# A change to a kernel

A Trainium2 kernel in raw Bass. Each change is traced through the code before it is run; then its result is given, and at the end why.

## The inputs

From the reference program:

~~~python
kernel_name = 'mk_xattn_ffn_d4_seqx_r8_77b4ba'
~~~

The reference program's inputs, by name, type and shape:

~~~text
x: float32 [16, 64, 512]
ctx_4096: float32 [16, 64, 512]
mask_1x1xSxS2_ff0: float32 [1, 1, 64, 64]
L0_xattn_Wq: float32 [64, 64]
L0_xattn_bq: float32 [64]
L0_xattn_Wk: float32 [64, 64]
L0_xattn_bk: float32 [64]
L0_xattn_Wv: float32 [64, 64]
L0_xattn_bv: float32 [64]
L0_xattn_Wo: float32 [64, 64]
L0_xattn_bo: float32 [64]
L0_ffn_A: float32 [8, 16, 512]
L0_ffn_B: float32 [8, 512, 16]
L0_ffn_Wr: float32 [8, 512]
L0_ffn_br: float32 [8]
L1_xattn_Wq: float32 [1536, 512]
L1_xattn_Wk: float32 [384, 512]
L1_xattn_Wv: float32 [384, 512]
L1_xattn_Wo: float32 [512, 1536]
L1_ffn_A: float32 [4, 16, 512]
L1_ffn_B: float32 [4, 512, 16]
L1_ffn_Wr: float32 [4, 512]
L2_xattn_q_proj_w: float32 [4096, 512]
L2_xattn_k_proj_w: float32 [1024, 512]
L2_xattn_v_proj_w: float32 [1024, 512]
L2_xattn_o_proj_w: float32 [512, 4096]
L2_xattn_q_norm_w: float32 [128]
L2_xattn_k_norm_w: float32 [128]
L2_ffn_W_base: float32 [512, 512]
L2_ffn_b_base: float32 [512]
L2_ffn_W_router: float32 [8, 512]
L2_ffn_b_router: float32 [8]
L2_ffn_lora_A: float32 [8, 512, 16]
L2_ffn_lora_B: float32 [8, 16, 512]
L3_xattn_Wq: float32 [512, 4096]
L3_xattn_Wk: float32 [512, 1024]
L3_xattn_Wv: float32 [512, 1024]
L3_xattn_Wo: float32 [4096, 512]
L3_xattn_q_norm_w: float32 [128]
L3_xattn_k_norm_w: float32 [128]
L3_ffn_weight_packed: int32 [4096, 32]
L3_ffn_weight_scales: float32 [4096]
L3_ffn_weight_zeros: float32 [4096]
L3_ffn_bias: float32 [512]
~~~

## The kernel

This version passes the check below. Parts that the changes do not touch are left out, as marked.

~~~python
from contextlib import ExitStack
import numpy as np
import concourse.bass as bass
from concourse import mybir
ALU = mybir.AluOpType
ACT = mybir.ActivationFunctionType
AX = mybir.AxisListType
F32 = mybir.dt.float32
F32R = mybir.dt.float32r
I32 = mybir.dt.int32
P = 128
D = 512
KD = D // P
B, S = 16, 64
T = B * S // P
HG = 4
# ... lines 17 to 22 left out
START = 4
QC = 4 * P + 2 * P
CHUNKS = 6
# ... lines 26 to 29 left out
        self.slot0, self.n0, self.c0 = slot0, n0, c0
# ... lines 31 to 33 left out
        self.end = n0 + self.steps
        self.cols = HG * d + 2 * d
class Experts:
    def __init__(self, experts, rank, dense, slot, c0):
        self.e, self.r, self.dense, self.slot, self.c0 = experts, rank, dense, slot, c0
        self.er = experts * rank
        self.cols = self.er + experts
def build(nc, a):
    L1 = Attention(4, 96, 2, None, False, 1, START, 8)
    L2 = Attention(8, 128, 1, 1e-5, True, 0, L1.end, L1.c0 + CHUNKS * 4 + 4)
    L3 = Attention(8, 128, 2, 1e-6, False, 1, L2.end, L2.c0 + CHUNKS * 8 + 4)
    F0 = Experts(8, 16, False, 0, 0)
    F1 = Experts(4, 16, False, 1, L1.c0 + CHUNKS * 4)
    F2 = Experts(8, 16, True, 0, L2.c0 + CHUNKS * 8)
# ... lines 48 to 52 left out
    with ExitStack() as ctx:
# ... lines 54 to 58 left out
        X, o = at("x", [P, T, D], F32, base)
# ... lines 60 to 74 left out
        ident, o = at("ident", [P, P], F32, o)
# ... lines 76 to 104 left out
        qT, o = at("qT", [P, HG * P], F32, o)
        kT, o = at("kT", [P, 2 * P], F32, o)
# ... lines 107 to 118 left out
        lr, o = at("low_logits", [P, T, 136], F32, work)
# ... lines 120 to 134 left out
        wdq, o = at("w_dequant", [P, 4, 8, 32, 2], F32, o)
# ... lines 136 to 183 left out
        ps = {}
        for name in ("q", "kv", "qT", "kT", "s", "pT", "oT", "y"):
            ps[name] = ctx.enter_context(nc.psum_tensor("ps_" + name, [P, 512], F32))
        sems = {}
        def sem(name):
            if name not in sems:
                sems[name] = ctx.enter_context(nc.semaphore(name))
            return sems[name]
        STEP = {
            "pe": ["kv_mm", "q_mm", "qkT_mm", "s_mm", "pT_mm", "av_mm", "y_mm"],
            "act": ["v_hi", "qT_ev", "exp", "pT_hi", "oT_hi", "squared"],
            "dve": ["v_lo", "hat", "hat_k", "kT_ev", "smax", "ssub", "ssum", "srec", "prob", "pT_lo", "oT_lo", "x_add", "sumsq", "meansq"],
            "pool": ["rnorm"],
        }
        block = ctx.enter_context(nc.Block())
        def prime(eng, who):
            for name in STEP[who]:
                eng.sem_inc(sem(name), START)
        def tile_of(H, k, t, s):
# ... lines 203 to 208 stand in the diff
        def _(sp):
            sp.dma_start(w0[:, :, :], a["w0"]).then_inc(sem("w0_in"), 16)
            sp.dma_start(b0[:, :], a["b0"]).then_inc(sem("b0_in"), 16)
            for h in range(T // 2):
                sp.dma_start(ctxn[:, 2 * h:2 * h + 2, :], a["ctx"][2 * h * P:2 * (h + 1) * P, :].rearrange("(t p) d -> p t d", p=P))\
                    .then_inc(sem(f"ctx_in{h}"), 16)
            sp.dma_start(E0[:, :, :], a["head_sum"]).then_inc(sem("e_in"), 16)
            sp.dma_start(ETs[:, :, :], a["head_spread"]).then_inc(sem("e_in"), 16)
            sp.dma_start(ident[:, :], a["ident"]).then_inc(sem("small_in"), 16)
# ... lines 218 to 226 left out
            def load(c, k, src):
                if not isinstance(k, int) or k >= 2:
                    sp.wait_ge(sem("w_lo"), k - 1)
                rows, n = src.shape[0], src.shape[1]
                sp.dma_start(stage[c % 2][0:rows, 0:n], src).then_inc(sem(f"stage{c % 2}"), 16)
            def load_experts(f, src):
                for c in range(KD):
                    load(c, f.c0 + c, src[c])
# ... lines 235 to 250 left out
            sp.wait_ge(sem("x_add"), L1.end)
            sp.dma_start(Bf[0:F1.er, :], a["f1_b"]).then_inc(sem("ff_in"), 16)
# ... lines 253 to 255 left out
            sp.wait_ge(sem("x_add"), L2.end)
# ... lines 257 to 261 left out
            sp.wait_ge(sem("y_mm"), L3.end - T)
            sp.dma_start(packed[:, :, :], a["packed"].rearrange("(t p) c -> p t c", p=P)).then_inc(sem("pk_in"), 16)
            for t in range(T):
                sp.wait_ge(sem("dense_add"), T + t + 1)
                sp.dma_start(a["out"][t * P:(t + 1) * P, :], X[:, t, :]).then_inc(sem("out"), 16)
            sp.wait_ge(sem("out"), 16 * T)
        @block.tensor
        def _(pe):
# ... lines 270 to 275 left out
            def passes(out, groups):
                n = len(groups)
                for k, (sh, sl, mh, ml) in enumerate(groups):
                    pe.matmul(out, sh, mh, start=(k == 0), stop=False)
                    pe.matmul(out, sh, ml, start=False, stop=False)
                    last = pe.matmul(out, sl, mh, start=False, stop=(k == n - 1))
                return last
            def norm_T(phase, t):
                pe.wait_ge(sem("ln_xn"), phase * T + t + 1)
                if t >= 2:
                    pe.wait_ge(sem("ln_lo"), (phase - 1) * T + t - 1)
                bank = norm_bank(phase, t)
                for k in range(KD):
                    last = pe.transpose(bank[:, k * P:(k + 1) * P], xn[t % 2][:, k * P:(k + 1) * P], ident[:, :])
                last.then_inc(sem("ln_T"), 1)
            def windowed_attention():
# ... lines 292 to 314 left out
                def odd(w, h, m):
                    bank = ps[("y", "oT")[h]]
# ... lines 317 to 366 left out
                def out(t):
                    pe.wait_ge(sem("o_l0"), t + 3)
                    pe.wait_ge(sem("x_l0"), t + 1)
                    pe.matmul(ps["oT"][:, :], w0[:, 3, :], o0[:, :], start=True, stop=True).then_inc(sem("y_l0"), 1)
                pe.wait_ge(sem("e_cast"), 3)
                weight_sum()
                with pe.Fori(0, T // 2) as i:
                    for h in range(2):
                        t = i * 2 + h
                        pe.wait_ge(sem("spread_of"), t + 1)
                        for u in range(W0):
                            spread(t, h, u)
                            if u in SUM_AT:
                                windowsum(t, h, SUM_AT.index(u))
                            elif u + W0 in SUM_AT and h == 1:
                                windowsum(t - 1, 0, SUM_AT.index(u + W0))
                            elif u + W0 in SUM_AT:
                                with pe.If(i > 0):
                                    windowsum(t - 1, 1, SUM_AT.index(u + W0))
                            if u == W0 - 2:
                                rec_spread(t, h)
                            if u == 11 and h == 1:
                                out(t - 1)
                            elif u == 11:
                                with pe.If(i > 0):
                                    out(t - 1)
# ... lines 393 to 399 stand in the diff
                else:
                    wh, wl, cols, n_dense = WQh[f.slot], WQl[f.slot], f.cols, 0
                off = D if f is None or f.dense else 0
                products = lambda t, c: [(tile_of(HTh, k, t, 1), tile_of(HTl, k, t, 1), wh[:, k, c], wl[:, k, c])
                                         for k in range(KD)]
                def low_rank(t):
                    if cols:
# ... lines 407 to 413 stand in the diff
                        pe.wait_ge(sem("ln_lo"), (phase - 1) * T + t + 1)
                        if t >= 2:
# ... lines 416 to 422 stand in the diff
                        last = pe.transpose(ps[("qT", "kT")[h]][0:f.er, j * P:j * P + P],
                                            gated[:, 4 * h + j, 0:f.er], ident[:, :])
                    last.then_inc(sem("gT_mm"), 1)
                def expand(t):
                    pe.wait_ge(sem("gT_ev"), 2 * index + 1 + t // 4)
                    if t >= 2:
# ... lines 429 to 447 stand in the diff
                    norm_T(phase, t + 2)
                dense(4)
                dense(5)
                if f is not None:
                    gates_T(0)
                low_rank(6)
                low_rank(7)
                dense(6)
                dense(7)
                if f is None:
                    return
                pe.wait_ge(sem("ff_in"), 16 * (index + 1))
                if f.dense:
                    pe.wait_ge(sem("dense_add"), T)
                for t in range(4):
                    expand(t)
# ... lines 464 to 470 stand in the diff
                        pe.wait_ge(sem("w_lo"), g * CHUNKS + (l.c0 + KD))
                    pe.wait_ge(sem("ln_lo"), (phase - 1) * T + t + 1)
                    pe.wait_ge(sem("v_lo"), n)
                    pe.wait_ge(sem("hat_k"), n)
                    for j in range(l.tiles):
# ... lines 476 to 479 left out
                        last = passes(ps["kv"][:, j * 2 * d:(j + 1) * 2 * d],
                                      [(st_(HTh, k), st_(HTl, k), WQh[slot][:, k, HG * d:cols],
                                        WQl[slot][:, k, HG * d:cols]) for k in range(KD)])
                    last.then_inc(sem("kv_mm"), 1)
                    pe.wait_ge(sem("hat"), n)
                    passes(ps["q"][:, 0:HG * d],
                           [(tile_of(HTh, k, t, 1), tile_of(HTl, k, t, 1),
                             WQh[slot][:, k, 0:HG * d], WQl[slot][:, k, 0:HG * d])
                            for k in range(KD)]).then_inc(sem("q_mm"), 1)
                def transpose_qk(n):
                    pe.wait_ge(sem("hat"), n + 1)
                    pe.wait_ge(sem("qT_ev"), n)
                    pe.wait_ge(sem("kT_ev"), n)
                    hat = qkh_of(n)
                    for h in range(HG):
                        pe.transpose(ps["qT"][0:d, h * P:(h + 1) * P], hat[:, h * d:(h + 1) * d], ident[:, :])
                    for j in range(l.tiles):
                        last = pe.transpose(ps["kT"][0:d, j * P:(j + 1) * P],
                                            hat[:, (HG + j) * d:(HG + j + 1) * d], ident[:, :])
                    last.then_inc(sem("qkT_mm"), 1)
                def scores(n):
                    pe.wait_ge(sem("qT_ev"), n + 1)
                    pe.wait_ge(sem("kT_ev"), n + 1)
                    pe.wait_ge(sem("ssub"), n)
                    for hp in range(2):
                        for b in range(NB):
                            c = (hp * NB + b) * l.keys
                            last = pe.matmul(ps["s"][:, c:c + l.keys], qT[0:d, (b * 2 + hp) * P:(b * 2 + hp + 1) * P],
                                             kT[0:d, b * l.keys:(b + 1) * l.keys], start=True, stop=True)
                    last.then_inc(sem("s_mm"), 1)
                def transpose_p(n):
                    pe.wait_ge(sem("prob"), n + 1)
                    pe.wait_ge(sem("pT_lo"), n)
                    if l.tiles == 2:
                        for b in range(NB):
                            for hp in range(2):
                                c = (hp * NB + b) * P
                                last = pe.transpose(ps["pT"][:, (b * 2 + hp) * P:(b * 2 + hp + 1) * P],
                                                    sc[:, c:c + P], ident[:, :])
                    else:
                        for hp in range(2):
                            last = pe.transpose(ps["pT"][:, hp * P:(hp + 1) * P], sc[:, hp * P:(hp + 1) * P],
                                                ident[:, :])
                    last.then_inc(sem("pT_mm"), 1)
                def values(n, v):
                    pe.wait_ge(sem("pT_lo"), n + 1)
                    pe.wait_ge(sem("v_lo"), n + 1)
                    pe.wait_ge(sem("oT_lo"), n)
                    if l.tiles == 2:
                        for b in range(NB):
                            c = slice(b * 2 * P, (b + 1) * 2 * P)
                            last = passes(ps["oT"][0:d, c], [(vh[v][:, b * d:(b + 1) * d], vl[v][:, b * d:(b + 1) * d],
                                                              pTh[:, c], pTl[:, c])])
                    else:
                        last = passes(ps["oT"][0:d, :], [(vh[v][:, 0:d], vl[v][:, 0:d], pTh[:, :], pTl[:, :])])
                    last.then_inc(sem("av_mm"), 1)
                def project_out(n, t, slot, g):
                    if t == 0:
                        pe.wait_ge(sem("w_lo"), g * CHUNKS + (l.c0 + CHUNKS))
                    pe.wait_ge(sem("oT_lo"), n + 1)
                    pe.wait_ge(sem("x_add"), n)
                    passes(ps["y"][:, :], [(oTh[0:d, h * P:(h + 1) * P], oTl[0:d, h * P:(h + 1) * P], WOh[slot][0:d, h, :], WOl[slot][0:d, h, :])
                                           for h in range(HG)]).then_inc(sem("y_mm"), 1)
                slots = [(l.slot0 + h) % 2 for h in range(2)]
                n0 = l.n0
                qkh_of = lambda n: qkh[parity[0]]
                parity = [0]
# ... lines 547 to 557 stand in the diff
                last_i = l.groups // 2 - 1
# ... lines 559 to 613 stand in the diff
            prime(act, "act")
            act.sem_inc(sem("dots_ev"), 2)
            act.sem_inc(sem("rspread_ev"), 1)
            for h in range(T // 2):
                act.dma_start(X[:, 2 * h:2 * h + 2, :], a["x"][2 * h * P:2 * (h + 1) * P, :].rearrange("(t p) d -> p t d", p=P))\
                    .then_inc(sem(f"x_in{h}"), 16)
            def copy(out, in_):
                return act.activation(out, in_, ACT.Copy)
            def cut_hi(c, k, out, rows, n, src_view=None):
# ... lines 623 to 629 left out
                copy(out, src).then_inc(sem("w_hi"), 1)
            def cut_experts(f, only=None):
                n = f.cols + (D if f.dense else 0)
                for c in range(KD) if only is None else (only,):
                    cut_hi(c, f.c0 + c, WQh[f.slot][:, c, 0:n], P, n)
            def cut_chunk(l, c, slot, g=None):
                if g is None:
                    k = l.c0 + c
                else:
                    k = g * (8 * CHUNKS) + 16 * ((l.c0 + c) // 2 + 1)
                if c < KD:
# ... lines 641 to 654 left out
            def windowed_attention():
# ... lines 656 to 666 left out
                copy(E0r[:, :, :], E0[:, :, :]).then_inc(sem("e_cast"), 1)
                def dots_out(w, h):
                    act.wait_ge(sem("odd_mm"), w * (T // 2) + (T // 2 + 4))
                    copy(row(dots, w + 1), ps[("y", "oT")[h]][:, :]).then_inc(sem("dots_ev"), 1)
                with act.Fori(0, W0 // 2) as i:
                    for h in range(2):
                        w = i * 2 + h
                        for m in range(T // 2):
                            act.wait_ge(sem("prod"), w * T + (2 * m + 2))
                            act.wait_ge(sem("odd_mm"), w * (T // 2) + (m + 1))
                            copy(proh[m][:, :], qk_prod[2 * m + 1][:, :]).then_inc(sem("prod_hi"), 1)
# ... lines 678 to 683 left out
                copy(ETr[:, :, :], ETs[:, :, :]).then_inc(sem("e_cast"), 1)
                act.wait_ge(sem("small_in"), SMALL)
                copy(ident_r[:, :], ident[:, :]).then_inc(sem("e_cast"), 1)
                act.wait_ge(sem("e_cast"), 2)
                with act.Fori(0, W0 // 2) as i:
# ... lines 689 to 693 left out
                    for h in range(2):
                        w = i * 2 + h
                        act.wait_ge(sem("e_exp"), w + 1)
                        copy(row(eh, w), row(dots, w + 1)).then_inc(sem("e_hi"), 1)
                with act.Fori(0, T // 2) as i:
                    for h in range(2):
                        t = i * 2 + h
                        act.wait_ge(sem("spread_mm"), t * W0 + W0)
                        copy(spread_of[h][:, :], row(ETr, t)).then_inc(sem("spread_of"), 1)
                        if h == 0:
                            act.wait_ge(sem("rec"), 1)
                            with act.If(i > T // 2 - 2):
                                cut_experts(F0)
                            with act.If(i < 1):
                                copy(rech[:, :], rec[:, :]).then_inc(sem("rec_hi"), 1)
                        act.wait_ge(sem("rspread_mm"), t + 1)
                        act.wait_ge(sem("o_l0"), t + 1)
                        copy(rspread[h][:, :], ps["y"][:, :]).then_inc(sem("rspread_ev"), 1)
# ... lines 712 to 719 stand in the diff
                        act.activation(z2[:, 4 * h:4 * h + 4, 0:f.e], z[:, 4 * h:4 * h + 4, 0:f.e], ACT.Exp)\
                            .then_inc(sem("gate_exp"), 1)
                def gates_T(h):
                    act.wait_ge(sem("gT_mm"), 2 * index + h + 1)
                    copy(gT[0:f.er, 4 * h:4 * h + 4, :].rearrange("p t n -> p (t n)"),
                         ps[("qT", "kT")[h]][0:f.er, :]).then_inc(sem("gT_ev"), 1)
# ... lines 726 to 728 left out
                low_rank(0)
                low_rank(1)
                norm_x(phase, 4)
                norm_x(phase, 5)
                low_rank(2)
                norm_hi(phase, 4)
                norm_hi(phase, 5)
                low_rank(3)
# ... lines 737 to 740 left out
                for t in range(4, 6):
                    low_rank(t)
                    norm_hi(phase, t + 2)
                gates_T(0)
                low_rank(6)
# ... lines 746 to 757 left out
            def attention(l, f, phase, cuts=()):
                d = l.d
                def v_and_squares(n, v):
                    act.wait_ge(sem("kv_mm"), n + 1)
                    act.wait_ge(sem("av_mm"), n - 3)
                    kv = ps["kv"][:, 0:l.tiles * 2 * d].rearrange("p (j c) -> p j c", j=l.tiles)
                    if l.norm_eps is not None:
                        act.wait_ge(sem("sumsq"), n - NORM0)
                        act.activation(sq[:, HG * d:(HG + l.tiles) * d].rearrange("p (j c) -> p j c", j=l.tiles),
                                       kv[:, :, 0:d], ACT.Square)
                    copy(vh[v][:, 0:l.tiles * d].rearrange("p (j c) -> p j c", j=l.tiles), kv[:, :, d:2 * d])\
                        .then_inc(sem("v_hi"), 1)
                    if l.norm_eps is not None:
                        act.wait_ge(sem("q_mm"), n + 1)
                        act.activation(sq[:, 0:HG * d], ps["q"][:, 0:HG * d], ACT.Square).then_inc(sem("squared"), 1)
                def qT_out(n):
                    act.wait_ge(sem("qkT_mm"), n + 1)
                    act.wait_ge(sem("s_mm"), n)
                    copy(qT[0:d, :].rearrange("p (b h q) -> p h b q", b=NB, h=HG),
                         ps["qT"][0:d, :].rearrange("p (h b q) -> p h b q", h=HG, b=NB)).then_inc(sem("qT_ev"), 1)
# ... lines 778 to 781 left out
                def pT_out(n):
                    act.wait_ge(sem("pT_mm"), n + 1)
                    act.wait_ge(sem("av_mm"), n)
                    if l.tiles == 2:
                        copy(pTh[:, :], ps["pT"][:, :]).then_inc(sem("pT_hi"), 1)
                    else:
                        for b in range(NB):
                            last = copy(pTh[b * S:(b + 1) * S, b * 2 * P:(b + 1) * 2 * P],
                                        block_of(b))
                        last.then_inc(sem("pT_hi"), 1)
                def block_of(b):
                    return ps["pT"][b * S:(b + 1) * S, 0:2 * P]
                by_head = lambda v: v[0:d, :].rearrange("p (h b q) -> p b h q", h=HG, b=NB)
                from_batch = lambda v: v[0:d, :].rearrange("p (b h q) -> p b h q", b=NB, h=HG)
                def oT_out(n):
                    act.wait_ge(sem("av_mm"), n + 1)
                    act.wait_ge(sem("y_mm"), n)
                    copy(by_head(oTh), from_batch(ps["oT"])).then_inc(sem("oT_hi"), 1)
                slots = [(l.slot0 + h) % 2 for h in range(2)]
                n0 = l.n0
                v_and_squares(n0, 0)
                norm_hi(phase, 4)
# ... lines 804 to 812 stand in the diff
                last_i = l.groups // 2 - 1
                with act.Fori(0, l.groups // 2) as i:
                    for s in range(2 * T):
                        n = i * (2 * T) + (n0 + s)
                        if s == 0:
                            with act.If(i > 0):
# ... lines 819 to 822 left out
                        if s >= 2 * T - 2:
                            with act.If(i < last_i):
                                v_and_squares(n + 2, (s + 2) % 4)
                            with act.If(i > last_i - 1):
                                for t in range(2):
                                    norm_hi(phase + 1, 2 * (s - 2 * T + 2) + t)
                        else:
                            v_and_squares(n + 2, (s + 2) % 4)
                        if s == 2 * T - 1:
                            with act.If(i < last_i):
# ... lines 833 to 880 left out
            for k in range(KD):
                act.wait_ge(sem("wdq_T"), k + 1)
                copy(WQh[1][:, k, 0:D], ps[("qT", "kT", "s", "pT")[k]][:, :]).then_inc(sem("wdq_hi"), 1)
# ... lines 884 to 890 left out
        def _(pool):
# ... lines 892 to 898 left out
            def cut_lo(c, k, out, hi, rows, n, src_view=None):
# ... lines 900 to 903 left out
                sub(out, src, hi.bitcast(F32)).then_inc(sem("w_lo"), 1)
# ... lines 905 to 916 left out
            def norm_rstd(phase, h):
# ... lines 918 to 921 left out
                pool.tensor_scalar(ve[:, tt], mv[:, tt, 1], LNEPS, None, ALU.add).then_inc(sem("ln_ve"), 1)
# ... lines 923 to 927 left out
            def attention(l, f, phase):
                def norms(n):
                    k = HG + l.tiles
                    m = n - NORM0
                    pool.wait_ge(sem("meansq"), m + 1)
                    pool.wait_ge(sem("hat"), n)
                    pool.tensor_tensor(rs[:, 0:k], ms[:, 0:k], mhalf[:, 0:k], ALU.pow).then_inc(sem("rnorm"), 1)
                slots = [(l.slot0 + h) % 2 for h in range(2)]
                if l.norm_eps is not None:
                    norms(l.n0)
                    norms(l.n0 + 1)
                last_i = l.groups // 2 - 1
                with pool.Fori(0, l.groups // 2) as i:
                    for s in range(2 * T):
                        n = i * (2 * T) + (l.n0 + s)
                        if l.norm_eps is not None:
                            if s >= 2 * T - 2:
                                with pool.If(i < last_i):
                                    norms(n + 2)
                            else:
                                norms(n + 2)
                        c = s % T - 1
                        if 0 <= c < CHUNKS:
                            slot = slots[(s // T + 1) % 2]
                            if s < T:
                                cut_chunk(l, c, slot, i * 2 + 1)
                            else:
                                with pool.If(i < last_i):
                                    cut_chunk(l, c, slot, i * 2 + 2)
                                if c < KD and f is not None:
                                    with pool.If(i > last_i - 1):
                                        cut_experts(f, (c,))
                        if s == 2 * T - 4:
                            with pool.If(i > last_i - 1):
                                norm_rstd(phase + 1, 0)
                norm_rstd(phase + 1, 1)
            def add_bias(phase, tiles):
                for t in tiles:
                    pool.wait_ge(sem("ln_xn"), phase * T + t + 1)
                    pool.tensor_tensor(X[:, t, :], X[:, t, :], bias[:, :], ALU.add).then_inc(sem("bias_add"), 1)
# ... lines 968 to 976 left out
            def pairs(first, end):
                with pool.Fori(first, end) as i:
# ... lines 979 to 985 left out
                    pool.tensor_tensor(psumd[2][:, :], psumd[2][:, :], psumd[3][:, :], ALU.add).then_inc(sem("quad"), 1)
# ... lines 987 to 1024 left out
        def _(dve):
# ... lines 1026 to 1036 left out
            def stats(t):
                dve.bn_stats(st[:, t, :], X[:, t, :]).then_inc(sem("ln_st"), 1)
# ... lines 1039 to 1042 left out
            def norm_lo(phase, t):
                dve.wait_ge(sem("ln_hi"), (phase - 1) * T + t + 1)
                sub(HTl[:, :, 2 * t:2 * t + 2, :, 1], norm_bank(phase, t)[:, :].rearrange("p (k b j) -> p k b j", k=KD, b=NB),
                    HTh[:, :, 2 * t:2 * t + 2, :, 1].bitcast(F32)).then_inc(sem("ln_lo"), 1)
            def windowed_attention():
# ... lines 1048 to 1052 left out
                def v_out(t):
                    dve.wait_ge(sem("l0_mm"), 2 * t + 2)
                    dve.tensor_scalar(V0[:, t, PAD0:PAD0 + D], ps[("q", "kv", "s", "qT", "kT", "pT")[(2 * t + 1) % 6]][:, :],
                                      b0[:, 2:3], None, ALU.add).then_inc(sem("v_ev"), 1)
# ... lines 1057 to 1111 left out
                    dve.scalar_tensor_tensor(row(X, t), ps["oT"][:, :], b0[:, 3:4], row(X, t), ALU.add, ALU.add)\
                        .then_inc(sem("x_l0"), 1)
                def stats_l0(t):
                    dve.wait_ge(sem("x_l0"), t + 2)
                    dve.bn_stats(row(st, t), row(X, t)).then_inc(sem("ln_st"), 1)
                with dve.Fori(0, T // 2) as i:
                    for h in range(2):
                        t = i * 2 + h
                        for u in range(W0):
# ... lines 1121 to 1127 left out
                            if u == 6 and h == 0:
                                with dve.If(i < 1):
                                    dve.wait_ge(sem("e_sum"), 1)
                                    dve.reciprocal(rec[:, :], ps["oT"][:, :]).then_inc(sem("rec"), 1)
# ... lines 1132 to 1138 left out
            def gating(f, index, h, meanwhile=lambda: None):
                e = f.e
                tt = slice(4 * h, 4 * h + 4)
                dve.wait_ge(sem("lr_ev"), index * T + 4 * h + 4)
# ... lines 1143 to 1161 left out
                elif index == 1:
# ... lines 1163 to 1169 left out
                    link(dve.tensor_tensor(pv, pv, qv, ALU.add))
                    link(dve.tensor_reduce(wv, pv, AX.X, ALU.add))
# ... lines 1172 to 1174 left out
                    link(dve.tensor_reduce(s1, ev, AX.X, ALU.add))
                    link(dve.reciprocal(t1, s1))
                    link(dve.scalar_tensor_tensor(gv, ev, 4.0, over_e(zt), ALU.mult, ALU.mult))
                else:
                    link(dve.tensor_tensor(pv, as_j(zv), as_e(zv), ALU.subtract))
                    link(dve.tensor_scalar(pv, pv, 0.0, None, ALU.max))
                    link(dve.tensor_reduce(wv, pv, AX.X, ALU.add))
                    link(dve.tensor_scalar(wv, wv, 1.0, None, ALU.is_lt))
                    dve.tensor_reduce(r1, wv, AX.X, ALU.add)
                    link(dve.tensor_tensor(ev, wv, zv, ALU.mult))
                    link(dve.tensor_reduce(s1, ev, AX.X, ALU.add))
                    link(dve.reciprocal(t1, r1))
                    link(dve.scalar_tensor_tensor(s1, s1, -1.0, t1, ALU.add, ALU.mult))
                    link(dve.tensor_tensor(ev, zv, over_e(zs), ALU.subtract))
                    link(dve.tensor_scalar(gv, ev, 0.0, None, ALU.max))
                dve.tensor_tensor(gated[:, tt, 0:f.er].rearrange("p t (e r) -> p t e r", e=e),
                                  lr[:, tt, 0:f.er].rearrange("p t (e r) -> p t e r", e=e),
                                  gv.unsqueeze(3).to_broadcast([P, 4, e, f.r]), ALU.mult).then_inc(sem("gated"), 1)
            def dense_add(n_dense, tiles):
# ... lines 1194 to 1200 stand in the diff
                dense = (lambda *tiles: dense_add(0, tiles)) if f.dense else (lambda *tiles: None)
                def x_update(t):
                    dve.wait_ge(sem("ff_mm"), index * T + t + 1)
                    dve.tensor_tensor(X[:, t, :], X[:, t, :], ps[("oT", "y")[t % 2]][:, :], ALU.add)\
                        .then_inc(sem("x_ff"), 1)
                def x_stats(t):
                    dve.wait_ge(sem("x_ff"), index * T + t + 1)
                    stats(t)
                def first_two():
                    x_update(0)
                    x_update(1)
                norm_lo(phase, 4)
                norm_lo(phase, 5)
                gating(f, index, 0)
                dense(0, 1, 2, 3)
                norm_lo(phase, 6)
                norm_lo(phase, 7)
                dense(4, 5)
                if f.dense:
                    gating(f, index, 1)
                    dense(6, 7)
                    dve.wait_ge(sem("dense_add"), T)
                    first_two()
                else:
                    gating(f, index, 1, first_two)
                x_update(2)
                x_stats(0)
                x_update(3)
                x_stats(1)
                x_stats(2)
                x_stats(3)
                mean_var(phase + 1, 0)
                x_update(4)
                x_update(5)
                x_stats(4)
                x_update(6)
                x_stats(5)
                x_update(7)
                x_stats(6)
                x_stats(7)
                mean_var(phase + 1, 1)
                for t in range(4):
                    norm_lo(phase + 1, t)
            def attention(l, norm_w, phase, dequantise=None):
                d, keys = l.d, l.keys
                nq = HG + l.tiles
                def v_rest(n, v):
                    dve.wait_ge(sem("v_hi"), n + 1)
                    kv = ps["kv"][:, 0:l.tiles * 2 * d].rearrange("p (j c) -> p j c", j=l.tiles)
                    sub(vl[v][:, 0:l.tiles * d].rearrange("p (j c) -> p j c", j=l.tiles), kv[:, :, d:2 * d],
                        vh[v][:, 0:l.tiles * d].rearrange("p (j c) -> p j c", j=l.tiles).bitcast(F32))\
                        .then_inc(sem("v_lo"), 1)
# ... lines 1253 to 1263 left out
                def hats(n, p):
# ... lines 1265 to 1269 left out
                    if l.norm_eps is None:
                        dve.tensor_copy(k_out, kv).then_inc(sem("hat_k"), 1)
                        dve.tensor_copy(qkh[p][:, 0:HG * d], ps["q"][:, 0:HG * d]).then_inc(sem("hat"), 1)
                    else:
# ... lines 1274 to 1276 left out
                        dve.tensor_tensor(qkh[p][:, 0:HG * d].rearrange("p (h c) -> p h c", h=HG),
                                          ps["q"][:, 0:HG * d].rearrange("p (h c) -> p h c", h=HG),
                                          rs[:, 0:HG].unsqueeze(2).to_broadcast([P, HG, d]), ALU.mult)\
                            .then_inc(sem("hat"), 1)
                def kT_out(n):
                    dve.wait_ge(sem("qkT_mm"), n + 1)
                    dve.wait_ge(sem("s_mm"), n)
                    src = ps["kT"][0:d, 0:l.tiles * P]
                    if norm_w is None:
                        dve.tensor_copy(kT[0:d, 0:l.tiles * P], src).then_inc(sem("kT_ev"), 1)
                    else:
                        dve.tensor_scalar(kT[0:d, 0:l.tiles * P], src, norm_w, None, ALU.mult).then_inc(sem("kT_ev"), 1)
# ... lines 1289 to 1291 left out
                def score_rest(n):
                    dve.wait_ge(sem("s_mm"), n + 1)
                    dve.wait_ge(sem("pT_mm"), n)
                    if l.masked:
                        dve.scalar_tensor_tensor(s3, p3, l.scale, mask[:, :].unsqueeze(1).to_broadcast([P, 4, keys]),
                                                 ALU.mult, ALU.add).then_inc(sem("masked"), 1)
                        dve.wait_ge(sem("masked"), n - l.n0 + 1)
# ... lines 1299 to 1301 left out
                    dve.tensor_reduce(smx[:, :], src, AX.X, ALU.max).then_inc(sem("smax"), 1)
                    dve.wait_ge(sem("smax"), n + 1)
                    sub(s3, src, over_k(smx)).then_inc(sem("ssub"), 1)
                def probs(n):
                    dve.wait_ge(sem("exp"), n + 1)
                    dve.tensor_reduce(ssum[:, :], s3, AX.X, ALU.add).then_inc(sem("ssum"), 1)
# ... lines 1308 to 1311 left out
                def pT_rest(n):
                    dve.wait_ge(sem("pT_hi"), n + 1)
                    if l.tiles == 2:
                        sub(pTl[:, :], ps["pT"][:, :], pTh[:, :].bitcast(F32)).then_inc(sem("pT_lo"), 1)
                    else:
                        for b in range(NB):
                            c = slice(b * 2 * P, (b + 1) * 2 * P)
                            r = slice(b * S, (b + 1) * S)
                            last = sub(pTl[r, c], ps["pT"][r, 0:2 * P], pTh[r, c].bitcast(F32))
                        last.then_inc(sem("pT_lo"), 1)
                by_head = lambda v: v[0:d, :].rearrange("p (h b q) -> p b h q", h=HG, b=NB)
                from_batch = lambda v: v[0:d, :].rearrange("p (b h q) -> p b h q", b=NB, h=HG)
                def oT_rest(n):
                    dve.wait_ge(sem("oT_hi"), n + 1)
                    sub(by_head(oTl), from_batch(ps["oT"]), by_head(oTh).bitcast(F32)).then_inc(sem("oT_lo"), 1)
                def x_update(n, t):
                    dve.wait_ge(sem("y_mm"), n + 1)
                    dve.tensor_tensor(X[:, t, :], X[:, t, :], ps["y"][:, :], ALU.add).then_inc(sem("x_add"), 1)
                n0 = l.n0
                if l.tiles == 1:
                    for v in (pTh, pTl):
                        for b in range(NB):
                            dve.memset(v[b * S:(b + 1) * S, (1 - b) * 2 * P:(2 - b) * 2 * P].bitcast(F32), 0.0)
# ... lines 1335 to 1343 stand in the diff
                    for s in range(2 * T):
                        n = i * (2 * T) + (n0 + s)
                        score_rest(n)
                        if s == 0:
                            with dve.If(i > 0):
                                oT_rest(n - 1)
# ... lines 1350 to 1352 left out
                        if s >= 2 * T - 2:
                            with dve.If(i < last_i):
# ... lines 1355 to 1359 left out
                        if s == 2 * T - 1:
                            with dve.If(i < last_i):
# ... lines 1362 to 1365 left out
                        if s >= 2 * T - 2:
                            with dve.If(i < last_i):
                                hats(n + 2, s % 2)
                            with dve.If(i > last_i - 1):
                                for t in range(2):
                                    norm_lo(phase + 1, 2 * (s - 2 * T + 2) + t)
                        else:
                            hats(n + 2, s % 2)
                        if s == 0:
                            with dve.If(i > 0):
                                x_update(n - 1, T - 1)
                        else:
                            x_update(n - 1, (s - 1) % T)
                        if s > T:
                            with dve.If(i > last_i - 1):
                                dve.wait_ge(sem("x_add"), n0 + (l.groups - 2) * T + s)
# ... lines 1382 to 1389 stand in the diff
                stats(T - 1)
                mean_var(phase + 1, 1)
            def dequantise(step):
                shape = [P, 4, 8, 32]
                if step == 0:
                    dve.wait_ge(sem("pk_in"), 16)
                    dve.tensor_scalar(low4[:, :, :], packed[:, :, :], 15, None, ALU.bitwise_and).then_inc(sem("nibbles"), 1)
                elif step == 1:
                    dve.tensor_scalar(packed[:, :, :], packed[:, :, :], 4, 15, ALU.logical_shift_right, ALU.bitwise_and)\
                        .then_inc(sem("nibbles"), 1)
                elif step < 4:
                    nib = (low4, packed)[step - 2]
                    dve.wait_ge(sem("nibbles"), step - 1)
                    dve.tensor_tensor(wdq[:, :, :, :, step - 2], nib[:, :, :].rearrange("p t (g c) -> p t g c", g=8),
                                      wsc[:, :, :].unsqueeze(3).to_broadcast(shape), ALU.mult).then_inc(sem("wdq_mul"), 1)
                else:
                    dve.wait_ge(sem("wdq_mul"), step - 3)
                    w = wdq[:, :, :, :, step - 4]
                    dve.tensor_tensor(w, w, wze[:, :, :].unsqueeze(3).to_broadcast(shape), ALU.add).then_inc(sem("wdq"), 1)
            windowed_attention()
            for t in range(4):
                norm_lo(1, t)
            experts(F0, 1)
            attention(L1, None, 2)
            experts(F1, 3)
# ... lines 1415 to 1500 left out
~~~

## The check

Each version is built for the chip and then run in the instruction-level simulator with its race detector on. The run must end, and the outputs must be finite and agree with the reference within bounds. A version can fail by a data race, a semaphore race, a deadlock, NaN or inf, wrong values, a read of memory that it has not written, or a refusal by the build. The simulator fills memory that was never written with NaN and refuses most reads of bytes that still belong to an earlier tile. The race detector takes semaphore waits and drains, with what follows from them, as order. Queue order serves between TensorE's matmuls and transposes, except in the row-tile case below; on another engine it does not order a compute instruction's write after an earlier compute instruction's read, whatever the distance. It also counts as data races, when nothing orders them, two engines on one PSUM bank and 32-partition quadrant, reads included; two matmuls from different row tiles of one tiling mode into one bank and quadrant; and two Pool instructions in which different Q7 cores both read or both write the same 16 partitions, the cores being counted from each operand's start partition. A wait on an engine's compute instruction covers its earlier compute instructions. Most reads of SBUF or PSUM bytes last written under another tensor's name are refused, padding included.

## Change 1, to the kernel above

~~~diff
--- before.py
+++ after.py
@@ -203,6 +203,10 @@
             return H[:, k, 2 * t:2 * t + 2, :, s].rearrange("p b j -> p (b j)")
         def row(t3, i):
             return t3[:, bass.ds(i, 1), :].rearrange("p a b -> p (a b)")
+        def lr_bank(t, cols):
+            return ps["kT"][:, 256 * t:256 * t + cols] if t < 2 else ps[("s", "pT")[t % 2]][:, 0:cols]
+        def dense_bank(t, first_beside):
+            return ps["qT"] if t == 0 and first_beside else ps[("oT", "y")[t % 2]]
         def norm_bank(phase, t):
             return ps[(("s", "pT"), ("q", "kv"))[phase % 2][t % 2]]
         @block.sync
@@ -393,7 +397,14 @@
                 for k in (SUMS - 2, SUMS - 1):
                     windowsum(T - 1, 1, k)
                 out(T - 1)
-            def experts(f, phase, index, x_done):
+            def dequantised_T(k):
+                pe.wait_ge(sem("wdq"), 2)
+                bank = ps[("qT", "kT", "s", "pT")[k]]
+                wk = wdq[:, :, :, :, :].rearrange("p t g j e -> p t (g j e)")
+                for o_ in range(4):
+                    last = pe.transpose(bank[:, o_ * P:(o_ + 1) * P], wk[:, o_, k * P:(k + 1) * P], ident[:, :])
+                last.then_inc(sem("wdq_T"), 1)
+            def experts(f, phase, index, x_done, part=None):
                 xf = index * T
                 if f is None:
                     wh, wl, cols, n_dense = WQh[1], WQl[1], 0, T
@@ -407,7 +418,7 @@
                         pe.wait_ge(sem("ln_lo"), (phase - 1) * T + t + 1)
                         if t >= 2:
                             pe.wait_ge(sem("lr_ev"), index * T + t - 1)
-                        passes(ps[("s", "pT")[t % 2]][:, 0:cols], products(t, slice(off, off + cols)))\
+                        passes(lr_bank(t, cols), products(t, slice(off, off + cols)))\
                             .then_inc(sem("lr_mm"), 1)
                 def dense(t):
                     if off:
@@ -416,7 +427,7 @@
                             pe.wait_ge(sem("dense_add"), n_dense + t - 1)
                         elif t == 1:
                             pe.wait_ge(sem("x_add"), x_done)
-                        passes(ps[("oT", "y")[t % 2]][:, :], products(t, slice(0, D))).then_inc(sem("dense_mm"), 1)
+                        passes(dense_bank(t, f is not None)[:, :], products(t, slice(0, D))).then_inc(sem("dense_mm"), 1)
                 def gates_T(h):
                     pe.wait_ge(sem("gated"), 2 * index + h + 1)
                     for j in range(4):
@@ -429,19 +440,33 @@
                         pe.wait_ge(sem("x_ff"), xf + t - 1)
                     pe.matmul(ps[("oT", "y")[t % 2]][:, :], gT[0:f.er, t, :], Bf[0:f.er, :],
                               start=True, stop=True).then_inc(sem("ff_mm"), 1)
+                if part is not None:
+                    if f is not None:
+                        if part == 0:
+                            pe.wait_ge(sem("w_lo"), f.c0 + KD)
+                        if part < 2:
+                            low_rank(part)
+                        else:
+                            dense(0)
+                    elif part > 0:
+                        dequantised_T(part - 1)
+                    return
                 if f is None:
+                    dequantised_T(2)
+                    dequantised_T(3)
                     pe.wait_ge(sem("wdq_lo"), KD)
-                else:
+                elif index == 0:
                     pe.wait_ge(sem("w_lo"), f.c0 + KD)
-                for t in range(3):
-                    low_rank(t)
+                    low_rank(0)
+                    low_rank(1)
+                low_rank(2)
                 if f is None:
                     dense(0)
                     dense(1)
                 norm_T(phase, 4)
                 norm_T(phase, 5)
                 low_rank(3)
-                for t in range(2 if f is None else 0, 4):
+                for t in range(2 if f is None else 1, 4):
                     dense(t)
                 for t in range(4, 6):
                     low_rank(t)
@@ -464,7 +489,7 @@
                 gates_T(1)
                 for t in range(4, T):
                     expand(t)
-            def attention(l, phase):
+            def attention(l, phase, fill=()):
                 d, cols = l.d, l.cols
                 def project(n, t, slot, g):
                     if t == 0:
@@ -547,11 +572,9 @@
                 for t in range(4):
                     norm_T(phase, t)
                 project(n0, 0, slots[0], 0)
-                norm_T(phase, 4)
-                norm_T(phase, 5)
+                for t in range(4, T):
+                    norm_T(phase, t)
                 project(n0 + 1, 1, slots[0], 0)
-                norm_T(phase, 6)
-                norm_T(phase, 7)
                 transpose_qk(n0)
                 pe.wait_ge(sem("ln_lo"), phase * T)
                 scores(n0)
@@ -559,55 +582,57 @@
                 with pe.Fori(0, l.groups // 2) as i:
                     for s in range(2 * T):
                         n = i * (2 * T) + (n0 + s)
-                        def ahead2():
+                        def full_step():
                             u = (s + 2) % (2 * T)
                             project(n + 2, u % T, slots[u // T], i * 2 + (s + 2) // T)
-                        if s >= 2 * T - 2:
-                            with pe.If(i < last_i):
-                                ahead2()
-                            with pe.If(i > last_i - 1):
-                                if s == 2 * T - 2:
-                                    pe.wait_ge(sem("v_lo"), l.end)
-                                    pe.wait_ge(sem("hat"), l.end)
-                                for t in range(2):
-                                    norm_T(phase + 1, 2 * (s - 2 * T + 2) + t)
-                        else:
-                            ahead2()
+                            transpose_qk(n + 1)
+                            transpose_p(n)
+                            if s == 0:
+                                with pe.If(i > 0):
+                                    project_out(n - 1, T - 1, slots[1], 0)
+                            else:
+                                project_out(n - 1, (s - 1) % T, slots[(s - 1) // T], i * 2 + (s - 1) // T)
+                            scores(n + 1)
+                            values(n, s % 4)
                         parity[0] = (s + 1) % 2
-                        if s == 2 * T - 1:
-                            with pe.If(i < last_i):
+                        if s < 2 * T - 2:
+                            full_step()
+                            continue
+                        with pe.If(i < last_i):
+                            full_step()
+                        with pe.If(i > last_i - 1):
+                            if s == 2 * T - 2:
+                                pe.wait_ge(sem("v_lo"), l.end)
+                                pe.wait_ge(sem("hat"), l.end)
+                                norm_T(phase + 1, 0)
+                                norm_T(phase + 1, 1)
                                 transpose_qk(n + 1)
-                        else:
-                            transpose_qk(n + 1)
-                        transpose_p(n)
-                        if s == 0:
-                            with pe.If(i > 0):
-                                project_out(n - 1, T - 1, slots[1], 0)
-                        else:
-                            project_out(n - 1, (s - 1) % T, slots[(s - 1) // T], i * 2 + (s - 1) // T)
-                        if s == 2 * T - 1:
-                            with pe.If(i < last_i):
+                            else:
+                                norm_T(phase + 1, 2)
+                                norm_T(phase + 1, 3)
+                            project_out(n - 1, s - 1 - T, slots[1], i * 2 + 1)
+                            if s == 2 * T - 1 and fill:
+                                fill[0]()
+                            transpose_p(n)
+                            if s == 2 * T - 2:
                                 scores(n + 1)
-                        else:
-                            scores(n + 1)
-                        values(n, s % 4)
+                            elif fill:
+                                fill[1]()
+                            values(n, s % 4)
+                            if s == 2 * T - 1 and fill:
+                                fill[2]()
                 project_out(l.end - 1, T - 1, slots[1], 0)
             windowed_attention()
             for t in range(4):
                 norm_T(1, t)
             experts(F0, 1, 0, 0)
-            attention(L1, 2)
+            def ahead(*of):
+                return [(lambda k=k: experts(*of, part=k)) for k in range(3)]
+            attention(L1, 2, ahead(F1, 3, 1, L1.end))
             experts(F1, 3, 1, L1.end)
-            attention(L2, 4)
+            attention(L2, 4, ahead(F2, 5, 2, L2.end))
             experts(F2, 5, 2, L2.end)
-            attention(L3, 6)
-            for k in range(KD):
-                pe.wait_ge(sem("wdq"), 2)
-                bank = ps[("qT", "kT", "s", "pT")[k]]
-                wk = wdq[:, :, :, :, :].rearrange("p t g j e -> p t (g j e)")
-                for o_ in range(4):
-                    last = pe.transpose(bank[:, o_ * P:(o_ + 1) * P], wk[:, o_, k * P:(k + 1) * P], ident[:, :])
-                last.then_inc(sem("wdq_T"), 1)
+            attention(L3, 6, ahead(None, 7, 3, L3.end))
             experts(None, 7, 3, L3.end)
         @block.scalar
         def _(act):
@@ -712,8 +737,8 @@
             def experts(f, phase, cuts):
                 index = (phase - 1) // 2
                 def low_rank(t):
-                    act.wait_ge(sem("lr_mm"), index * T + t + 1)
-                    copy(lr[:, t, 0:f.cols], ps[("s", "pT")[t % 2]][:, 0:f.cols]).then_inc(sem("lr_ev"), 1)
+                    act.wait_ge(sem("lr_mm"), index * T + max(t, 1) + 1)
+                    copy(lr[:, t, 0:f.cols], lr_bank(t, f.cols)).then_inc(sem("lr_ev"), 1)
                 def gate_exp(h):
                     if index < 2:
                         act.wait_ge(sem("gate_in"), 2 * index + h + 1)
@@ -804,9 +829,9 @@
                 norm_x(phase, 6)
                 norm_hi(phase, 5)
                 norm_x(phase, 7)
-                v_and_squares(n0 + 1, 1)
                 norm_hi(phase, 6)
                 norm_hi(phase, 7)
+                v_and_squares(n0 + 1, 1)
                 qT_out(n0)
                 for cut_one in cuts:
                     cut_one()
@@ -1194,7 +1219,7 @@
                 for t in tiles:
                     dve.wait_ge(sem("dense_mm"), n_dense + t + 1)
                     dve.wait_ge(sem("bias_add"), n_dense + t + 1)
-                    dve.tensor_tensor(X[:, t, :], X[:, t, :], ps[("oT", "y")[t % 2]][:, :], ALU.add)\
+                    dve.tensor_tensor(X[:, t, :], X[:, t, :], dense_bank(t, n_dense == 0)[:, :], ALU.add)\
                         .then_inc(sem("dense_add"), 1)
             def experts(f, phase):
                 index = (phase - 1) // 2
@@ -1335,9 +1360,13 @@
                 for k in range(2):
                     v_rest(n0 + k, k)
                     sum_squares(n0 + k)
+                    if k == 0:
+                        norm_lo(phase, 4)
+                        norm_lo(phase, 5)
                     hats(n0 + k, k)
-                    norm_lo(phase, 4 + 2 * k)
-                    norm_lo(phase, 5 + 2 * k)
+                    if k == 0:
+                        norm_lo(phase, 6)
+                        norm_lo(phase, 7)
                 kT_out(n0)
                 last_i = l.groups // 2 - 1
                 with dve.Fori(0, l.groups // 2) as i:
@@ -1382,8 +1411,9 @@
                                 stats(s - 1 - T)
                                 if s == 2 * T - 4:
                                     mean_var(phase + 1, 0)
-                                if dequantise and s >= T + 2:
-                                    dequantise(s - T - 2)
+                                if dequantise and T + 2 <= s < T + 5:
+                                    dequantise(2 * (s - T - 2))
+                                    dequantise(2 * (s - T - 2) + 1)
                 oT_rest(l.end - 1)
                 x_update(l.end - 1, T - 1)
                 dve.wait_ge(sem("x_add"), l.end)
~~~

### Trace

1. Hunks in order.
- New helpers: `lr_bank` (t<2: bank kT, columns 256t onward; else s/pT) and `dense_bank` (t=0 beside: qT; else oT/y).
- PE: `dequantised_T(k)` is split out and `experts` gains `part`.
- PE `low_rank` and `dense` use the new banks.
- PE `experts`: the parts run as fills, and the `w_lo` wait is conditional.
- PE `attention`: prologue runs norm_T 4..7 before `project(n0 + 1)`; the last two steps are reordered, with fills at s=15.
- ACT `low_rank` waits for `max(t, 1) + 1`; `v_and_squares(n0+1)` moves after norm_hi 7.
- DVE: dense_add bank; prologue norm_lo order; dequantise runs two steps per s, at s=10, 11, 12 instead of one at s=10..15.

2. Do the two low-rank results in kT collide? With T=8, columns are 0..135 and 256..391 at most, inside 512. Group 0 is complete before group 1's start clears the bank's bits. ACT reads only after `lr_mm` reaches index*8+2, so no PE write to kT overlaps the read. The next kT write is gates_T(1), behind `gated` 2*index+2, which follows `lr_ev` through gating. That closes.

3. Is kT free at fill[0]? At s=14 of the last trip, `scores(n + 1)` waits `kT_ev` and `qT_ev` up to l.end, so DVE and ACT have read both banks. For F0, low_rank(0) waits `ln_lo` 1, whose norm_lo stands after DVE's windowed attention and itself waits on ACT's norm_hi. Both earlier streams are covered.

4. Does dense(0) in qT meet gates_T(0)? PE issues gates_T(0) after dense(5), which waits `dense_add` 4, so DVE has read qT. DVE uses `n_dense == 0` for F2 and PE `f is not None`: same bank. For the last dense pass both give oT. Consistent.

5. Can the fills deadlock? At s=15, project_out(l.end-2) waits `x_add` l.end-2, from DVE's s=14 x_update, which is behind norm_lo 0 and 1; so the `ln_lo` waits of low_rank(0) and (1) are met. `w_lo` f.c0+4: Pool cuts experts c=0..3 at s=9..12, and norm_rstd(phase+1, 0) follows the c=3 cut at s=12. The new tiles' norm depends on that, so the wait is already met. ACT's cutting lines are left out.

6. Moving project_out before transpose_p at s=14 and 15: it needs oT_rest(n-1), which DVE issues right after score_rest(n), before pT_rest. ACT's corresponding lines are left out, though the `s == 0` guard stands at the head of the step. No cycle appears in what is printed.

7. Prologue: PE norm_T 6 waits `ln_lo` for tile 4 and norm_T 7 for tile 5. DVE issues norm_lo 4 and 5 after v_rest(n0) and sum_squares(n0), which need only project(n0). ACT does norm_hi 4..7 before v_and_squares(n0+1), matching DVE's norm_lo 6, 7 before v_rest(n0+1). The order agrees.

8. lr tiles 0 and 1 may now be written by ACT before PE's last project_out. Does low_logits lie over a live attention buffer? ACT has passed oT_out(l.end-1), hence `av_mm` l.end, so of the attention's q, k, v, score, pT and oT buffers in SBUF only the oT buffers remain in use. Which buffers stand at `work` is left out; no finding rests on it.

9. dequantise. Step counts first: s=10 gives 0, 1; s=11 gives 2, 3; s=12 gives 4, 5. All six run, and `wdq` reaches 2 before PE's fill needs it. `pk_in` follows y_mm ≥ L3.end-8, issued by PE at s=8, so s=10 can proceed.

10. Now neighbours inside a pair. Step 0: `dve.wait_ge(sem("pk_in"), 16)`, then a tensor_scalar reading `packed`, writing `low4`, incrementing `nibbles`. Step 1 follows at once: `dve.tensor_scalar(packed[:, :, :], packed[:, :, :], 4, 15, ...)`, with no wait at all. It overwrites `packed`, which step 0 reads. Is that write ordered after that read?

11. Formerly step 1 ran at s=11. Between them stood `dve.wait_ge(sem("smax"), n + 1)` in score_rest and `dve.wait_ge(sem("x_add"), ...)`, waits on DVE's own later instructions that cover step 0. Now the two calls are adjacent in one `if`, and neither wait lies between. The check says that on an engine other than TensorE, queue order does not order a write after an earlier read. The Trainium skill's Vector engine page likewise warns that the DRAIN is no data-visibility fence and that same-engine dependencies need a semaphore. All of dequantise's lines are printed, so no hidden wait can help. The suspicion stands: write-after-read on `packed`, unordered.

12. The other pairs: step 2 waits `nibbles` 1, step 3 `nibbles` 2, step 4 `wdq_mul` 1, step 5 `wdq_mul` 2. Each covers its read after write; 4 and 5 touch different halves. Only step 1 is bare.

13. Weighing: banks, counts and waits of the PE reordering close on printed lines, apart from the overlay at `work` and ACT's hidden lines. The unguarded `packed` overwrite is met on every schedule, in the last trip of L3 at s=10. The forecast is a data race reported between dequantise steps 0 and 1.

Verdict before the run: it fails with a data race (chance of passing: 5 in 100).

### Result

The version passed the check.

## Why change 1 passed

A near version failed with a data race:

~~~text
PsumBankConflict: PSUM bank conflict (core 0): Activation READ(ps_kT) and the earlier PE WRITE(ps_kT) both use PSUM bank 3, partitions 0-31, and nothing orders them: the earlier instruction is PE instruction #616 and engine Activation is only synchronized with PE instructions through #604.
Prior Instruction I-983 :  PE Matmult out=[dt.float32@ps_kT_set+256:[[512, 128], [1, 136]]] in=[dt.float32r@wqkv_hi0_52_set+2304:[[3072, 128], [1, 136]], dt.float32r@hT_lo_51_set+6401:[[8192, 128], [2, 128]]] start_tensor_calc=False stop_tensor_calc=True tile_size=(128, 128) tile_position=(0, 0)  update:S[lr_mm]++1
[cut]
~~~

From that version to this one:

~~~diff
--- before.py
+++ after.py
@@ -738,5 +738,5 @@
                 index = (phase - 1) // 2
                 def low_rank(t):
-                    act.wait_ge(sem("lr_mm"), index * T + t + 1)
+                    act.wait_ge(sem("lr_mm"), index * T + max(t, 1) + 1)
                     copy(lr[:, t, 0:f.cols], lr_bank(t, f.cols)).then_inc(sem("lr_ev"), 1)
                 def gate_exp(h):
~~~

The easiest place to break is the new `lr_bank`, which puts the low-rank results of tiles 0 and 1 in one bank, `ps["kT"]`, at columns 0 and 256. Disjoint columns give no protection: the check and the PSUM page of the Trainium skill both count a conflict by bank and 32-partition quadrant.

`act.wait_ge(sem("lr_mm"), index * T + max(t, 1) + 1)` makes the read of tile 0 wait for tile 1's group as well. With index 0 the value is 2 instead of 1.

The near version waited for 1. Its message names an Activation read of `ps_kT` against PE #616, writing at `ps_kT_set+256`, with Activation synchronised only through #604. One `passes` group is 4 × 3 = 12 matmuls, so #604 is likely the end of tile 0's group and #616 the end of tile 1's. The 136 columns, with offset 2304 = 3 × 768 in slot 0, fit F0.

The later PE write to the bank, `gates_T(1)`, waits for `gated`, which follows `lr_ev`.

For `packed`, the run shows only that the checker reported nothing. The printed lines do not show why.

On a chip. No chip run of this version is shown, and a pass in the simulator leaves that open.

The trace in hindsight. Step 2 had the real risk right, though it took the value 2 without asking what the wait for 1 would allow.

Steps 11 and 13 went wrong in weight; what steps 10 and 12 read from the printed lines is true. From `dve.tensor_scalar(packed[:, :, :], packed[:, :, :], 4, 15, ...)` standing with no wait after step 0, they forecast a race "on every schedule". The run reported none. The passing version still has those adjacent lines, so what orders them, or why the checker is silent, is not shown; the rule as stated in the check does point to a report.

Step 11 also leaned on the Vector engine page beyond its text. That page warns about a read after a write; of the pipe flush it says the next instruction does not start until the pipe empties, but that one that is not held starts earlier, and it says nothing of a write after an earlier read. It should have kept apart the checker's rule and the page's warning.

To carry over. When two results are moved into one PSUM bank, check that the first reader on another engine waits for the last TensorE write to that bank and quadrant, not only for the write of its own columns, unless the later write itself waits for that read.
